# A change to a kernel

A Trainium2 kernel in Tile. Each change is traced through the code before it is run; then its result is given, and at the end why.

## The inputs

The reference program's inputs, by name, type and shape:

~~~text
x: float32 [8, 512, 32, 32]
L0_conv_gn_w: float32 [512]
L0_conv_gn_b: float32 [512]
L0_conv_qkv_w: float32 [1536, 512]
L0_conv_qkv_b: float32 [1536]
L0_conv_proj_w: float32 [512, 512]
L0_conv_proj_b: float32 [512]
L1_conv_gn_w: float32 [512]
L1_conv_gn_b: float32 [512]
L1_conv_wq: float32 [512, 512]
L1_conv_bq: float32 [512]
L1_conv_wk: float32 [512, 512]
L1_conv_bk: float32 [512]
L1_conv_wv: float32 [512, 512]
L1_conv_bv: float32 [512]
L1_conv_wp: float32 [512, 512]
L1_conv_bp: float32 [512]
~~~

## The kernel

This version passes the check below. Parts that the changes do not touch are left out, as marked.

~~~python
import math
from contextlib import ExitStack
import concourse.bass as bass
import concourse.tile as tile
from concourse import bass_isa, mybir
from concourse._compat import with_exitstack
from concourse.masks import make_identity
F32 = mybir.dt.float32
BF = mybir.dt.bfloat16
I32 = mybir.dt.int32
AF = mybir.ActivationFunctionType
ALU = mybir.AluOpType
AX = mybir.AxisListType
P = 128
B, C, HH, WW = 8, 512, 32, 32
T = HH * WW
CC = C // P
NT = T // P
NH = T // 512
HEADS = 8
PAIRS = HEADS // 2
CH = C // HEADS
GS = C // 32
EPS = 1e-5
LEVELS = 255.0
# ... lines 26 to 31 stand in the diff
V_HB = V_QKB + 2 * PAIRS
V_N = V_HB + HEADS
WP0, WQ1, WK1, WV1, WP1, NQ1, NK1, NV1 = range(8)
@with_exitstack
def attn_pair_kernel(
    ctx: ExitStack,
# ... lines 38 to 44 left out
):
    nc = tc.nc
    PSUM = bass.MemoryType.PSUM
    x_v = x.rearrange("b (cc p) h w -> b p cc (h w)", p=P)
    out_v = out.rearrange("b (cc p) h w -> b p cc (h w)", p=P)
    const = ctx.enter_context(tc.tile_pool(name="const", bufs=1))
    small = ctx.enter_context(tc.tile_pool(name="small", bufs=4))
    dram = ctx.enter_context(tc.tile_pool(name="dram", bufs=1, space=bass.MemoryType.DRAM))
# ... lines 53 to 60 left out
    with tc.tile_pool(name="band", bufs=1) as band:
# ... lines 62 to 69 left out
    nc.vector.tensor_scalar(gavg, gavg, 1.0 / GS, None, ALU.mult)
    ident = const.tile([P, P], F32, name="ident")
    make_identity(nc, ident)
    last_mm = [None]
    def mm(*args, **kw):
        ins = nc.tensor.matmul(*args, **kw).ins
# ... lines 76 to 93 stand in the diff
        d = small.tile([P, n], F32, tag=f"gd{n}", name=f"gd_{nm}")
        nc.vector.tensor_sub(d, mv[:, :, 0], ps)
        mean = small.tile([P, n], F32, tag=f"gmean{n}", name=f"gmean_{nm}")
        nc.vector.tensor_copy(mean, ps)
        nc.vector.tensor_mul(d, d, d)
        nc.vector.tensor_add(d, d, mv[:, :, 1])
        yield
        ps2 = bank(f"gps2_{nm}")[:, 0:n]
        mm(ps2, lhsT=gavg, rhs=d, start=True, stop=True)
        rstd = small.tile([P, n], F32, tag=f"grstd{n}", name=f"grstd_{nm}")
        nc.vector.tensor_scalar(rstd, ps2, EPS, None, ALU.add)
        nc.gpsimd.tensor_tensor(rstd, rstd, mhalf[:, 0:n], ALU.pow)
        nc.vector.tensor_mul(rstd, rstd, vec[:, wcol + c0 : wcol + c0 + n])
        for hf in range(NH):
            for i, cc in enumerate(ccs):
                put(hf, lambda i=i, cc=cc, hf=hf: nc.vector.tensor_scalar(
                    dst(cc, hf), src(cc, hf), mean[:, i : i + 1], rstd[:, i : i + 1],
                    ALU.subtract, ALU.mult,
                ))
                if fine and i % 2 == 1:
                    yield
        if not fine:
            yield
    def group_norm(src, dst, wcol, bank, nm):
        for _ in norm_steps(src, dst, wcol, bank, nm):
            pass
    q_d = [[dram.tile([P, T], F32, tag=f"q{b}_{j}", name=f"q_d{b}_{j}") for j in range(PAIRS)]
           for b in range(B)]
    k_d = [[dram.tile([P, T], F32, tag=f"k{b}_{j}", name=f"k_d{b}_{j}") for j in range(PAIRS)]
           for b in range(B)]
    v_d = [dram.tile([P, NT, C], F32, tag=f"v{b}", name=f"v_d{b}") for b in range(B)]
# ... lines 125 to 128 left out
    flag = const.tile([P, 1], I32, name="flag")
    with ExitStack() as fast:
        wts = fast.enter_context(tc.tile_pool(name="wts", bufs=1))
        def pair_ps(name):
            return ps_s.tile([P, 2, 512], F32, tag="s", name=name)
        def av_bank(name):
            return ps_v.tile([P, 512], F32, tag="v", name=name)
        def bank(name):
            return ps_o.tile([P, 512], F32, tag="o", name=name)
# ... lines 138 to 148 stand in the diff
        cut, at = {}, 0
        for name, n in (
            ("qmax", N_MAX), ("kmax", N_MAX), ("vmax", NT * B), ("qmin", B * PAIRS),
            ("kmin", B * PAIRS), ("vmin", NT + (B - 1) * NT // 2),
        ):
            cut[name] = rcs[:, at : at + n]
            at += n
        qmax, kmax, vmax, qmin, kmin, vmin = cut.values()
        rs_d = [dram.tile([4, 512], F32, tag=f"rs{n}", name=f"rs_d{n}") for n in range(B * PAIRS)]
        rs1_d = [dram.tile([4, P], F32, tag=f"rs1{n}", name=f"rs1_d{n}") for n in range(B * NH)]
        def weigh(ps, terms):
            n = len(terms) * CC
            for i, (w, wide) in enumerate(terms):
                for e in range(CC):
                    mm(
# ... lines 164 to 176 left out
        with tc.tile_pool(name="p1w", bufs=1) as p1w, tc.tile_pool(name="p1", bufs=3) as p1, tc.tile_pool(
            name="p1o", bufs=4
        ) as p1o, tc.tile_pool(name="ps_1", bufs=8, space=PSUM) as ps_1:
# ... lines 180 to 184 left out
            col = {n: 0 for n in ("qmax", "kmax", "vmax", "vmin")}
# ... lines 186 to 188 left out
            def load_folded(tag, ij):
                two = l1p.tile([P, 2, CC, C], F32, tag=tag, name=f"wn_{tag}")
# ... lines 191 to 212 left out
            vs = room[:, 0:4, :].rearrange("p s (k n) -> p s k n", k=CC // 2)
# ... lines 214 to 218 left out
            def weight_sums():
                tt = nc.vector.tensor_tensor
# ... lines 221 to 246 left out
            def token_sums(b):
# ... lines 248 to 251 left out
                tt = nc.vector.tensor_tensor
# ... lines 253 to 267 left out
            def qk_block(b, j):
                a, _, c, d = quarters(b)
                t1, t2, t3, t4 = (cs[b][:, i] for i in range(4))
                a11, a12, a22 = wqkv[:, K0, 0:C], wqkv[:, K1, 0:C], wqkv[:, K1, C : 2 * C]
                s1, s2, s3, s4 = ss
# ... lines 273 to 278 left out
                def product(ps, w, r, start):
                    for i in range(CC // 2):
                        mm(
                            ps, lhsT=w[:, i, bass.ts(j, P)], rhs=r[:, i, :],
                            start=start and i == 0, stop=(i == CC // 2 - 1), skip_group_check=True,
                        )
                def keep(dst, bias):
                    nc.scalar.activation(dst, x, AF.Identity, bias=bias)
# ... lines 287 to 316 left out
            def v_block(b, n):
                a, _, c, d = quarters(b)
                t1, t2, t3, t4 = (cs[b][:, i] for i in range(4))
# ... lines 320 to 324 left out
                u = l1p.tile([P, 2, 2, C // 2], F32, tag="rs", name=f"uv_{b}_{n}")
                u4 = l1p.tile([P, 2, C // 2], F32, tag="rs1", name=f"uv4_{b}_{n}")
                v = [p1o.tile([P, 2, C], F32, tag="v2", bufs=3, name=f"v1_{b}_{n}_{i}")
                     for i in range(2)]
                vlo, vhi = vb[:, :, 0 : C // 2], vb[:, :, C // 2 : C]
                def product(ps, h, w, start):
                    for t in range(2):
                        for i in range(CC // 2):
                            mm(
                                ps[:, t, :], lhsT=h[:, i, bass.ts(2 * n + t, P)], rhs=w[:, i, :],
                                start=start and t == 0 and i == 0, stop=(i == CC // 2 - 1), skip_group_check=True,
                            )
# ... lines 337 to 394 left out
            part = norm(0, CC)
# ... lines 396 to 408 left out
            ahead = prepare(1)
            more = weight_sums()
# ... lines 411 to 433 left out
            for t in range(NT):
# ... lines 435 to 445 left out
                vt = p1o.tile([P, 2, C], F32, tag="v2", bufs=3, name=f"v1_0_{t}")[:, 0, :]
# ... lines 447 to 456 left out
            for b in range(1, B):
# ... lines 458 to 461 left out
                ahead = prepare(b + 1) if b + 1 < B else iter(())
                for n in range(2):
                    blocks = (qk_block(b, 2 * n), qk_block(b, 2 * n + 1), v_block(b, n))
# ... lines 465 to 473 left out
        for i, (src, op, sg) in enumerate((
            (qmax, ALU.max, 1.0), (kmax, ALU.max, 1.0), (vmax, ALU.max, 1.0),
            (qmin, ALU.min, -1.0), (kmin, ALU.min, -1.0), (vmin, ALU.min, -1.0),
        )):
            nc.vector.tensor_reduce(ext[:, i : i + 1], src, AX.X, op)
            nc.vector.tensor_scalar(
                ext[:, i : i + 1], ext[:, i : i + 1], sg, 0.0, ALU.mult, ALU.max
# ... lines 481 to 484 left out
        nc.vector.tensor_scalar(scl, scl, 1.0 / LEVELS, 1e-8, ALU.mult, ALU.max)
# ... lines 486 to 488 left out
        nc.vector.tensor_scalar(zp, zp, MAGIC, MAGIC, ALU.add, ALU.subtract)
        nc.vector.tensor_scalar(bhi, zp, -1.0, MAGIC + LEVELS, ALU.mult, ALU.add)
        nc.vector.tensor_scalar(
            esc, scl[:, 0:1], scl[:, 1:2], 1.0 / math.sqrt(CH), ALU.mult, ALU.mult
        )
        ps_s = fast.enter_context(tc.tile_pool(name="ps_s", bufs=2, space=PSUM))
        ps_v = fast.enter_context(tc.tile_pool(name="ps_v", bufs=2, space=PSUM))
        ps_o = fast.enter_context(tc.tile_pool(name="ps_o", bufs=2, space=PSUM))
        qkp = fast.enter_context(tc.tile_pool(name="qkp", bufs=2))
        ptp = fast.enter_context(tc.tile_pool(name="ptp", bufs=6))
# ... lines 499 to 506 stand in the diff
            nc.vector.tensor_scalar(dst, raw, bhi[:, i : i + 1], MAGIC, ALU.min, ALU.subtract)
        HALF = (slice(0, CH), slice(CH, P))
        QUAD = P // 4
        def row_sums(accs, bank, nm):
            sm = bank(f"sm_{nm}")
            n = accs[0].shape[-1]
            for i, acc in enumerate(accs):
                mm(
                    sm[i * QUAD : (i + 1) * QUAD, 0:n], lhsT=ones[:, 0:QUAD], rhs=acc,
                    start=True, stop=True,
                )
            return sm[:, 0:n]
        def inverse(sm, rows, at, scratch, nm):
            nc.scalar.copy(rows, sm)
            k = rows.shape[-1] // QUAD
            spread = small.tile([P, 16], F32, tag="spread", name=f"spread_{nm}")[:, 0:k]
            nc.sync.dma_start(
                spread, rows[0:P:QUAD, :].rearrange("r (p k) -> r p k", k=k)
            )
            def rest():
                r = rcs[:, at : at + k]
                nc.vector.reciprocal(r, spread)
                nc.sync.dma_start(scratch.rearrange("r (p k) -> (r p) k", k=k), r)
            return rest
        ao = {}
# ... lines 532 to 550 stand in the diff
        def later(name, delay, work):
            if alone:
                work()
            else:
                chores.append((name, now + delay, work))
        def chore(passed=1):
            nonlocal now
            now += passed
            for i, (_, due, work) in enumerate(chores):
                if due <= now:
                    del chores[i]
                    work()
                    break
        def settle(what):
            while True:
                i = next((i for i, c in enumerate(chores) if c[0] == what), None)
                if i is None:
                    break
                chores.pop(i)[2]()
        def attention():
            units = [(b, j, hf, s) for b in range(B) for j in range(PAIRS) for hf in range(NH)
                     for s in range(NT)]
            pairs = {}
            pairs[0, 0] = load_pair(0, 0)
            pts, accs, avs = {}, {}, {}
            def scores(u, wait=False):
# ... lines 577 to 581 left out
                st = pair_ps(f"st_{nm}_{s}")
# ... lines 583 to 587 left out
                pt = ptp.tile([P, 2, 512], F32, tag="p", name=f"pt_{nm}_{s}")
# ... lines 589 to 593 left out
                    accs[b, j, hf] = accp.tile([P, 2, 512], F32, tag="acc", name=f"acc_{nm}")
                acc = accs[b, j, hf]
                first = pts[u - 1] if s == 1 else acc
# ... lines 597 to 600 left out
            def weighted(u):
# ... lines 602 to 604 left out
                pt = pts.pop(u)
# ... lines 606 to 610 left out
            def finish(b, j, hf):
                nm = f"{b}_{j}"
                if hf == 0:
                    ao[b, j] = aop.tile([P, NH, 512], F32, tag="ao", name=f"ao_{nm}")
                aot = ao[b, j]
                nc.scalar.copy(aot[:, hf, :], avs.pop((b, j, hf)))
                if hf == 0:
                    return
                sm = row_sums(
                    [accs[b, j, h][:, i, :] for h in range(NH) for i in range(2)], av_bank, nm
                )
                for h in range(NH):
                    del accs[b, j, h]
                rs = l1p.tile([P, NH, 512], F32, tag="rs", name=f"rs_{nm}")
                n = b * PAIRS + j
                rest = inverse(sm, rs[:, 0, :], n * 16, rs_d[n], nm)
                def divide():
                    nc.vector.scalar_tensor_tensor(aot, aot, scl[:, 2:3], rs, ALU.mult, ALU.mult)
                def spread():
                    rest()
                    for h in range(NH):
                        for i, r in enumerate(HALF):
                            m = 2 * h + i
                            nc.sync.dma_start(
                                rs[r, h, :], rs_d[n][m : m + 1, :].partition_broadcast(CH)
                            )
                    later("ao", 5, divide)
                later("ao", 4, spread)
# ... lines 639 to 644 left out
            for u in range(0, len(units), 4):
                b, j, hf, s = units[u]
                settle("sum")
                if hf == 0 and s == 0:
                    n = b * PAIRS + j + 1
                    if n < B * PAIRS:
                        pairs[divmod(n, PAIRS)] = load_pair(*divmod(n, PAIRS))
# ... lines 652 to 657 left out
                for n in range(2):
                    if n == late:
                        weighted(u + 2)
                        weighted(u + 3)
                        if s == NT - 4:
                            finish(b, j, hf)
                    if n == 0 and u + 4 < len(units):
                        scores(u + 6, wait=True)
                        scores(u + 7, wait=True)
# ... lines 667 to 673 stand in the diff
                for oc in range(CC):
                    dma(
                        xts[b][:, oc, bass.ts(hf, 512)], x_v[b, :, oc, bass.ts(hf, 512)]
                    )
        def load_wp(b, dma):
# ... lines 679 to 693 stand in the diff
                    ps = bank(f"pj_{b}_{hf}_{oc}")
                    for cc in range(CC):
                        mm(
                            ps, lhsT=wp0[:, cc, bass.ts(oc, P)], rhs=ao[b, cc][:, hf, :],
                            start=(cc == 0), stop=(cc == CC - 1),
                        )
                    xx = xts[b][:, oc, bass.ts(hf, 512)]
# ... lines 701 to 710 stand in the diff
        tt = nc.vector.tensor_tensor
        def quarters(b, hf):
            return [
# ... lines 714 to 720 stand in the diff
                if hf == 0:
# ... lines 722 to 728 stand in the diff
                    )
                    for hf in range(NH):
                        h11, h12, h21, h22 = quarters(b, hf)
                        t1, t2, t4 = (sums[b][:, i, hf] for i in range(3))
                        for args in (
                            (t1, h12, h11), (h12, h22, h12), (t2, h22, t1), (t4, h21, t2)
                        ):
                            put(hf, lambda args=args: tt(*args, ALU.subtract))
                yield
        def inverse1(b, hf, acc):
            nm = f"l1_{b}_{hf}"
            sm = row_sums([acc[:, bass.ts(i, P)] for i in range(4)], bank, nm)
            rs = l1p.tile([P, 512], F32, tag="rs1", name=f"rs1_{b}_{hf}")
            n = b * NH + hf
            inverse(sm, rs[:, 0:P], NR0 + n * 4, rs1_d[n], nm)()
            nc.sync.dma_start(
# ... lines 745 to 759 stand in the diff
            keep(0, x)
            yield 1
            product(1, y, True)
            add(0, y)
            yield 2
            product(2, x, False)
            keep(1, x)
            yield 3
            product(3, y, True)
            yield 4
            product(4, x, False)
# ... lines 771 to 778 stand in the diff
            yield 7
        def kept(nm, spare=False):
# ... lines 781 to 812 stand in the diff
            r11, r21, r22, v1, v2, v3, v4 = rights
            spare = b == B - 1 and n == 1
            u = kept(nm, spare)
            return seven(
                nm,
                ((h11, r11), (h21, r21), (t2, v2), (t1, v3), (h3, v1), (t4, r22), (h22, v4)),
                lambda n, ps: nc.scalar.copy(u[n], ps),
                whole,
                lambda n, ps: add(n, ps, u[n]),
                av_bank if spare else bank,
            )
        def v_block2(b, n, vt):
            (w11, _), (w21, w22), (v1, v2), (v3, v4) = (
                [t[:, i] for i in range(2)] for t in wms[b]
            )
            def part(row, col):
                m = n * NT // 2 + 2 * row
                return vt[:, m : m + 2, col * 256 : (col + 1) * 256]
            return from_tokens(
                f"v2ps_{b}_{n}", b, n, (w11, w21, w22, v1, v2, v3, v4),
# ... lines 833 to 936 stand in the diff
            def wa_rows(e):
                return wa[:, e // 2 : e // 2 + 3 : 2, e % 2, :]
            def wm_rows(e):
                return wm[e // 2][:, :, e % 2, :]
            for rows, lw, rw in ((wa_rows, NQ1, NK1), (wm_rows, NV1, WP1)):
                for e in range(CC):
                    ps = bank(f"fold_{lw}_{e}")
                    for d in range(CC):
                        mm(
# ... lines 946 to 948 left out
                    nc.scalar.copy(rows(e), ps.rearrange("p (a n) -> p a n", a=2))
                    yield 4.0
            wide = l1p.tile([P, 3, CC, P], F32, tag="g", name="wide")
            for i, col in enumerate((V_GN1B, V_BQ, V_BV)):
                widen(wide[:, i], col)
# ... lines 954 to 956 left out
            for i, (dst, w, w2) in enumerate(
                ((gb, wa_rows, plain(NK1)), (ob, wm_rows, plain(WP1)))
            ):
                ps = bank(f"fold_b{i}")
                yield from weigh(ps, ((w, wide[:, 0]), (w2, wide[:, 1 + i])))
                by_channel(dst, ps)
            nc.vector.tensor_add(ob, ob, vec[:, V_BP : V_BP + CC])
            a11, a12, a21, a22, s1, s2, s4 = (wa[:, i] for i in range(7))
            tt(s1, a21, a22, ALU.add)
            tt(s2, s1, a11, ALU.subtract)
            tt(a21, a11, a21, ALU.subtract)
            tt(s4, a12, s2, ALU.subtract)
            (m11, m12), (m21, m22), (v1, v2), (v3, v4) = ([t[:, i] for i in range(2)] for t in wm)
            tt(v1, m11, m12, ALU.subtract)
            tt(v2, m22, v1, ALU.subtract)
            tt(v3, m22, m12, ALU.add)
            tt(v4, m21, v2, ALU.subtract)
# ... lines 974 to 988 stand in the diff
        F_FOLD = 4.0 * (8 + 4)
        F_FIRST = 12.0
        pos, done = 0.0, 0
        dense = True
        def advance():
            nonlocal pos, done
            step = next(att, None)
            pos, done = (math.inf, B) if step is None else (pos + step[0], step[1])
        def others():
            steps = None
            for b in range(B):
                if steps is None:
                    yield from project(b)
                    steps = norm1(b)
                steps = yield from layer1(b, steps)
# ... lines 1004 to 1012 left out
        for _ in range(LEAD):
# ... lines 1014 to 1027 left out
):
    nc = tc.nc
    PSUM = bass.MemoryType.PSUM
    const = ctx.enter_context(tc.tile_pool(name="gconst", bufs=1))
    small = ctx.enter_context(tc.tile_pool(name="gsmall", bufs=4))
# ... lines 1033 to 1035 left out
    t4 = ctx.enter_context(tc.tile_pool(name="t4", bufs=5))
    rawp = ctx.enter_context(tc.tile_pool(name="graw", bufs=2))
    ptp = ctx.enter_context(tc.tile_pool(name="gptp", bufs=4))
# ... lines 1039 to 1041 left out
    def bank(name):
        return ps_a.tile([P, 512], F32, tag="a", name=name)
# ... lines 1044 to 1053 left out
    for i, src in enumerate((rcp, bhi)):
# ... lines 1055 to 1063 left out
    def quant_qk(g):
        b, h = divmod(g, HEADS)
        j, o = divmod(h, 2)
        rows = slice(o * CH, (o + 1) * CH)
        raw = rawp.tile([P, T], F32, tag="raw", name=f"grqk_{g}")
# ... lines 1069 to 1078 left out
        ps = big_ps(f"gsm_{g}_{t}")
        for hf in range(NH):
# ... lines 1081 to 1096 left out
        for hf in range(NH):
# ... lines 1098 to 1108 left out
    def quant_v(b):
        vq[b] = act.tile([P, NT, HEADS, CH + 1], F32, tag="v", name=f"vq_{b}")
        nc.gpsimd.memset(vq[b][:, :, :, CH : CH + 1], 1.0)
        for t in range(0, NT, 2):
            raw = rawp.tile([P, 2, C], F32, tag="raw", name=f"grv_{b}_{t}")
# ... lines 1114 to 1120 left out
    def head(g, ao):
# ... lines 1122 to 1127 left out
        pts = {}
        def step_av(s):
            pt = pts.pop(s)
# ... lines 1131 to 1138 left out
        for s in range(NT):
# ... lines 1140 to 1148 left out
            pts[s] = ptp.tile([P, T], F32, tag="p", name=f"gpt_{g}_{s}")
# ... lines 1150 to 1157 left out
        un = t4.tile([P, T], F32, tag="t4", name=f"un_{g}")
        for hf in range(NH):
            nc.scalar.copy(un[0 : CH + 1, bass.ts(hf, 512)], av[hf][0 : CH + 1, :])
        sums = small.tile([P, NT], F32, tag="sums", name=f"sums_{g}")
        nc.sync.dma_start(sums, un[CH : CH + 1, :].rearrange("o (p j) -> o p j", j=NT))
        rs = small.tile([P, NT], F32, tag="rs", name=f"grs_{g}")
        nc.vector.reciprocal(rs, sums)
        nc.vector.tensor_scalar(rs, rs, scl[:, 2:3], None, ALU.mult)
        bc = t4.tile([P, T], F32, tag="t4", name=f"bc_{g}")
# ... lines 1167 to 1170 left out
    def project(w, src, xt, bcol, hf, nm):
        for oc in range(CC):
            ps = bank(f"{nm}_{hf}_{oc}")
            for cc in range(CC):
                nc.tensor.matmul(
                    ps,
                    lhsT=wres[:, w, cc, bass.ts(oc, P)],
                    rhs=src[:, cc, :],
                    start=(cc == 0),
                    stop=(cc == CC - 1),
                )
            xs_ = xt[:, oc, bass.ts(hf, 512)]
            nc.vector.scalar_tensor_tensor(
                xs_, ps, vec[:, bcol + oc : bcol + oc + 1], xs_, ALU.add, ALU.add
            )
# ... lines 1186 to 1192 left out
        for cc in range(CC):
# ... lines 1194 to 1198 left out
        for w, dst, bcol in ((WK1, kt, V_BK), (WQ1, qt, V_BQ)):
# ... lines 1200 to 1213 left out
        vt = act.tile([P, NT, C], F32, tag="v", name=f"gv2_{b}")
# ... lines 1215 to 1246 left out
        rows = [softmax_rows(n) for n in range(half)]
        for hf in range(NH):
# ... lines 1249 to 1281 left out
        ao = act.tile([P, CC, T], F32, tag="ah", name=f"gao_{b}")
        for h in range(HEADS):
            head(b * HEADS + h, ao)
        for hf in range(NH):
# ... lines 1286 to 1288 left out
_OUT = ((B, C, HH, WW), "float32")
# ... lines 1290 to 1323 left out
    arrays, args = {}, []
# ... lines 1325 to 1334 left out
~~~

## The check

Each version is built for the chip and then run in the instruction-level simulator with its race detector on. The run must end, and the outputs must be finite and agree with the reference within bounds. A version can fail by a data race, a semaphore race, a deadlock, NaN or inf, wrong values, a read of memory that it has not written, or a refusal by the build. The simulator fills memory that was never written with NaN and refuses most reads of bytes that still belong to an earlier tile. Tile gives a tile its slot at its first write; tiles of one tag take their slots in the order in which the code first writes them, while other ready work may be reordered; a deadlock over slots is found when the kernel is built.

## Change 1, to the kernel above

~~~diff
--- before.py
+++ after.py
@@ -26,6 +26,7 @@
 MAGIC = 1.5 * 2.0**23
 SM1 = 1.0 / math.sqrt(C)
 RS_LO, RS_HI = 1e-30, 1e20
+ALIKE = 8.0
 LEAD = 3
 IN_ORDER = mybir.DependencyInfo(mybir.DependencyClass.NoSync, mybir.DependencyReason.DATA)
 V_GN0W, V_GN0B, V_PB0, V_GN1W, V_GN1B, V_BQ, V_BK, V_BP, V_BV, V_QKB = range(0, 40, 4)
@@ -76,18 +77,25 @@
         if last_mm[0] is not None:
             tc.add_manual_dep(ins, last_mm[0].name, IN_ORDER, reason="order")
         last_mm[0] = ins
+    def stat_tiles(n, nm):
+        return (
+            small.tile([P, n, NH, 6], F32, tag=f"gst{n}", name=f"gst_{nm}"),
+            small.tile([P, n, 2], F32, tag=f"gmv{n}", name=f"gmv_{nm}"),
+        )
+    def aggregate(mv, st, i):
+        nc.vector.bn_aggr(mv[:, i, :], st[:, i, :, :].rearrange("p a s -> p (a s)"))
     def norm_steps(
-        src, dst, wcol, bank, nm, ccs=range(CC), fine=False, put=lambda hf, work: work()
+        src, dst, wcol, bank, nm, ccs=range(CC), fine=False, put=lambda hf, work: work(), mv=None
     ):
         n, c0 = len(ccs), ccs[0]
-        st = small.tile([P, n, NH, 6], F32, tag=f"gst{n}", name=f"gst_{nm}")
-        mv = small.tile([P, n, 2], F32, tag=f"gmv{n}", name=f"gmv_{nm}")
-        for i, cc in enumerate(ccs):
-            for hf in range(NH):
-                nc.vector.bn_stats(st[:, i, hf, :], src(cc, hf))
-            nc.vector.bn_aggr(mv[:, i, :], st[:, i, :, :].rearrange("p a s -> p (a s)"))
-            if fine and i + 1 < n:
-                yield
+        if mv is None:
+            st, mv = stat_tiles(n, nm)
+            for i, cc in enumerate(ccs):
+                for hf in range(NH):
+                    nc.vector.bn_stats(st[:, i, hf, :], src(cc, hf))
+                aggregate(mv, st, i)
+                if fine and i + 1 < n:
+                    yield
         yield
         ps = bank(f"gps_{nm}")[:, 0:n]
         mm(ps, lhsT=gavg, rhs=mv[:, :, 0], start=True, stop=True)
@@ -138,11 +146,11 @@
         wa = wts.tile([P, 7, CC // 2, C // 2], F32, name="wa")
         gb = wts.tile([P, CC], F32, name="gb")
         ob = wts.tile([P, CC], F32, name="ob")
-        raw_p = fast.enter_context(tc.tile_pool(name="raw", bufs=3))
+        raw_p = fast.enter_context(tc.tile_pool(name="raw", bufs=2))
         l1p = fast.enter_context(tc.tile_pool(name="l1p", bufs=1))
         wm_d = [dram.tile([P, 2, CC // 2, C // 2], F32, tag=f"wm{n}", name=f"wm_d{n}") for n in range(4)]
-        x1_d = [[[dram.tile([P, 512], F32, tag=f"x1_{b}_{oc}_{hf}", name=f"x1_d{b}_{oc}_{hf}")
-                  for hf in range(NH)] for oc in range(CC)] for b in range(B)]
+        x1_d = [[[dram.tile([P, 2, 512], F32, tag=f"x1_{b}_{r}_{hf}", name=f"x1_d{b}_{r}_{hf}")
+                  for hf in range(NH)] for r in range(2)] for b in range(B)]
         NR0, NR1 = B * PAIRS * 16, B * NH * 4
         rcs = l1p.tile([P, NR0 + NR1], F32, name="rcs")
         N_MAX = PAIRS * B * NH
@@ -499,8 +507,9 @@
         accp = fast.enter_context(tc.tile_pool(name="accp", bufs=3))
         aop = fast.enter_context(tc.tile_pool(name="aop", bufs=5))
         l2p = fast.enter_context(tc.tile_pool(name="l2p", bufs=1))
-        xp = fast.enter_context(tc.tile_pool(name="xp", bufs=4))
-        ptp1 = fast.enter_context(tc.tile_pool(name="ptp1", bufs=5))
+        xp = fast.enter_context(tc.tile_pool(name="xp", bufs=3))
+        ptp1 = fast.enter_context(tc.tile_pool(name="ptp1", bufs=2))
+        kept_u = l2p.tile([P, 3, 2, 256], F32, name="kept_u")
         def quant(raw, dst, i):
             nc.vector.tensor_scalar(raw, raw, rcp[:, i : i + 1], MAGIC, ALU.mult, ALU.add)
         def quant2(raw, dst, i):
@@ -532,19 +541,25 @@
         def load_pair(b, j):
             nm = f"{b}_{j}"
             raws = []
-            for i, src in enumerate((q_d[b][j], k_d[b][j], v_d[b][:, :, bass.ts(j, P)])):
+            def fetch(i, src):
                 raw = raw_p.tile([P, T], F32, tag="raw", name=f"raw_{nm}_{i}")
                 nc.sync.dma_start(
                     raw if i < 2 else raw.rearrange("p (t d) -> p t d", t=NT), src
                 )
                 raws.append(raw)
+            fetch(0, q_d[b][j])
+            fetch(1, k_d[b][j])
             qt = qkp.tile([P, T], BF, tag="q", name=f"q_{nm}")
             kt = qkp.tile([P, T], BF, tag="k", name=f"k_{nm}")
             vt = qkp.tile([P, NT, P], F32, tag="v", name=f"v_{nm}")
             todo = (qt, kt, vt.rearrange("p t d -> p (t d)"))
             for i in range(3):
+                if i == 2:
+                    later("quant", 8, lambda: fetch(2, v_d[b][:, :, bass.ts(j, P)]))
                 for step in (quant, quant2):
-                    later("quant", 4 + 2 * i, lambda i=i, step=step: step(raws[i], todo[i], i))
+                    later(
+                        "quant", (4, 6, 12)[i], lambda i=i, step=step: step(raws[i], todo[i], i)
+                    )
             return qt, kt, vt
         chores = []
         now = 0
@@ -667,7 +682,7 @@
                 chore(0)
                 last = (j, hf, s) == (PAIRS - 1, NH - 1, NT - 4)
                 yield 6.0 + (hf == NH - 1 and s == NT - 4), b + last
-        xts, sums, wms, wps = {}, {}, {}, {}
+        xts, sums, wms, wps, mvs = {}, {}, {}, {}, {}
         def load_x2(b, dma):
             xts[b] = l1p.tile([P, CC, T], F32, tag="h", name=f"h2_{b}")
             for hf in range(NH):
@@ -679,15 +694,18 @@
             wps[b] = l2p.tile([P, CC, C], F32, tag="sums", name=f"wp0_{b}")
             dma(wps[b], w_sq[WP0])
         def wm_tiles(b):
-            wms[b] = [
-                ptp1.tile([P, 2, CC // 2, C // 2], F32, tag="p1", name=f"wm_{b}_{n}") for n in range(4)
+            two = [
+                ptp1.tile([P, 4, CC // 2, C // 2], F32, tag="p1", name=f"wm_{b}_{n}")
+                for n in range(2)
             ]
+            wms[b] = [t[:, i : i + 2] for t in two for i in (0, 2)]
             return wms[b]
         def load_wm(b):
             for t, src in zip(wm_tiles(b), wm_d):
                 nc.scalar.dma_start(t, src)
-        def project(b):
+        def project(b, bank=bank):
             settle("ao")
+            st, mvs[b] = stat_tiles(CC, f"b{b}")
             wp0 = wps.pop(b)
             for hf in range(NH):
                 for oc in range(CC):
@@ -701,10 +719,13 @@
                     nc.vector.scalar_tensor_tensor(
                         xx, ps, vec[:, V_PB0 + oc : V_PB0 + oc + 1], xx, ALU.add, ALU.add
                     )
-                    nc.sync.dma_start(x1_d[b][oc][hf], xx)
+                    nc.vector.bn_stats(st[:, oc, hf, :], xx)
+                    if hf == NH - 1:
+                        aggregate(mvs[b], st, oc)
+                    nc.sync.dma_start(x1_d[b][oc // 2][hf][:, oc % 2, :], xx)
                     chore(2)
-                    if (hf, oc) in ((0, 1), (1, 0)):
-                        yield 1
+                if hf + 1 < NH:
+                    yield 1
             for k in [k for k in ao if k[0] == b]:
                 del ao[k]
         K0, K1 = slice(0, CC // 2), slice(CC // 2, CC)
@@ -714,7 +735,7 @@
                 xts[b][:, k, hf * 512 + i * 256 : hf * 512 + (i + 1) * 256]
                 for k in (K0, K1) for i in range(2)
             ]
-        def norm1(b):
+        def norm1(b, bank=bank):
             def at(cc, hf):
                 return xts[b][:, cc, bass.ts(hf, 512)]
             def put(hf, work):
@@ -722,7 +743,9 @@
                     work()
                 else:
                     later("h", 0, work)
-            for n, _ in enumerate(norm_steps(at, at, V_GN1W, bank, f"b{b}", put=put)):
+            for n, _ in enumerate(norm_steps(
+                at, at, V_GN1W, bank, f"b{b}", put=put, mv=mvs[b]
+            )):
                 if n == 2:
                     sums[b] = l2p.tile(
                         [P, 3, NH, CC // 2, 256], F32, tag="sums", name=f"sums2_{b}"
@@ -745,15 +768,16 @@
                 rs, rs1_d[n].rearrange("(o r) n -> o (r n)", o=1).partition_broadcast(P)
             )
             return rs
-        def seven(nm, pairs, keep, whole, add, bank=bank):
+        def seven(nm, pairs, keep, whole, add, bank=bank, third=None):
             x, y = (bank(f"{nm}_{i}").rearrange("p (t n) -> p t n", t=2) for i in range(2))
             def product(n, ps, start):
                 left, right = pairs[n]
+                k = left.shape[1]
                 for t in range(2):
-                    for i in range(CC // 2):
+                    for i in range(k):
                         mm(
                             ps[:, t, :], lhsT=left[:, i, bass.ts(t, P)], rhs=right[:, i, :],
-                            start=start and t == 0 and i == 0, stop=(i == CC // 2 - 1),
+                            start=start and t == 0 and i == 0, stop=(i == k - 1),
                             skip_group_check=True,
                         )
             product(0, x, True)
@@ -771,8 +795,13 @@
             keep(2, x)
             add(2, y)
             yield 5
-            product(5, x, False)
-            whole(x)
+            if third is None:
+                product(5, x, False)
+                whole(x)
+            else:
+                z = third(f"{nm}_2").rearrange("p (t n) -> p t n", t=2)
+                product(5, z, True)
+                add(3, z)
             yield 6
             product(6, y, False)
             add(1, y)
@@ -781,32 +810,43 @@
             if spare:
                 two = [ptp.tile([P, 2, 512], F32, tag="p", name=f"kept_{nm}_{i}") for i in range(2)]
                 return [t[:, i, :].rearrange("p (t n) -> p t n", t=2) for t in two for i in range(2)]
-            u = l2p.tile([P, 3, 2, 256], F32, tag="kept", name=f"kept_{nm}")
-            return [u[:, i] for i in range(3)]
+            return [kept_u[:, i] for i in range(3)]
+        def slots(gq):
+            return [gq[:, i] for i in (0, 3, 1, 5, 4, 2, 6)]
         def a_block(b, hf, gq):
             h11, h3, h21, h22 = quarters(b, hf)
             t1, t2, t4 = (sums[b][:, i, hf] for i in range(3))
             a11, a12, s3, a22, s1, s2, s4 = (wa[:, i] for i in range(7))
-            u = kept(f"a_{b}_{hf}")
+            spare = done >= B
+            u = kept(f"a_{b}_{hf}", spare)
+            g11, g12, g21, g22, v1, v2, v4 = slots(gq)
             def biased(dst, ps, row):
                 for t in range(2):
                     e = 2 * row + t
                     nc.scalar.activation(
                         dst[:, t, :], ps[:, t, :], AF.Identity, bias=gb[:, e : e + 1]
                     )
-            yield from seven(
+            def keep(n, ps):
+                biased(u[n], ps, min(n, 1))
+                if spare and n == 2:
+                    biased(u[3], ps, 0)
+            for step in seven(
                 f"g_{b}_{hf}",
                 ((a11, h11), (a12, h21), (s2, t2), (s3, h3), (s1, t1), (s4, h22), (a22, t4)),
-                lambda n, ps: biased(u[n], ps, min(n, 1)),
-                lambda ps: biased(gq[:, 1], ps, 0),
-                lambda n, ps: tt(gq[:, (0, 2, 3)[n]], ps, u[n], ALU.add),
-            )
-            g11, g12, g21, g22, v1, v2, v4 = (gq[:, i] for i in range(7))
-            for args in (
-                (v1, g11, g12, ALU.subtract), (g12, g22, g12, ALU.add),
-                (v2, g22, v1, ALU.subtract), (v4, g21, v2, ALU.subtract),
+                keep, lambda ps: biased(g12, ps, 0),
+                lambda n, ps: tt((g11, g21, g22, g12)[n], ps, u[n], ALU.add),
+                third=av_bank if spare else None,
             ):
-                later(f"g{hf}", 0, lambda args=args: tt(*args))
+                if step >= 6:
+                    for args in (
+                        (v1, g11, g12, ALU.subtract), (g12, g22, g12, ALU.add),
+                        (v2, g22, v1, ALU.subtract),
+                    ) if step == 6 else ((v4, g21, v2, ALU.subtract),):
+                        if hf == 0:
+                            later("g", 0, lambda args=args: tt(*args))
+                        else:
+                            tt(*args)
+                yield step
         def from_tokens(nm, b, n, rights, whole, add):
             h11, h3, h21, h22 = quarters(b, n)
             t1, t2, t4 = (sums[b][:, i, n] for i in range(3))
@@ -833,104 +873,193 @@
                 lambda ps: nc.scalar.copy(part(0, 1), ps),
                 lambda i, ps, u: tt(part(*((0, 0), (1, 0), (1, 1))[i]), ps, u, ALU.add),
             )
-        def s_block(b, hf, n, gq, pts):
-            g11, v3, g21, g22, v1, v2, v4 = (gq[:, i] for i in range(7))
-            pts[n] = [
-                ptp1.tile([P, 2, 512], F32, tag="p1", name=f"p2_{b}_{hf}_{n}_{i}") for i in range(2)
-            ]
+        def s_block(b, hf, n, gq, pts, gather):
+            g11, v3, g21, g22, v1, v2, v4 = slots(gq)
+            pts[n] = ptp1.tile([P, NT // 2, 512], F32, tag="p1", name=f"p2_{b}_{hf}_{n}")
             def part(row, col):
-                return pts[n][row][:, :, col * 256 : (col + 1) * 256]
+                return pts[n][:, 2 * row : 2 * row + 2, col * 256 : (col + 1) * 256]
             def exp(dst, src):
                 nc.scalar.activation(dst, src, AF.Exp, scale=SM1)
             def add(i, ps, u):
                 dst = part(*((0, 0), (1, 0), (1, 1))[i])
                 tt(dst, ps, u, ALU.add)
                 exp(dst, dst)
+                if i == 1:
+                    gather(pts[n], 1)
+            def whole(ps):
+                exp(part(0, 1), ps)
+                gather(pts[n], 0)
             return from_tokens(
-                f"s2_{b}_{hf}_{n}", b, n, (g11, g21, g22, v1, v2, v3, v4),
-                lambda ps: exp(part(0, 1), ps), add,
-            )
+                f"s2_{b}_{hf}_{n}", b, n, (g11, g21, g22, v1, v2, v3, v4), whole, add
+            )
+        def o_run(b, hf, vt, vs, ps_, pts, acc, rx, between):
+            a11, s3, a12, a22 = (
+                vt[:, m * NT // 2 : (m + 1) * NT // 2, r * 256 : (r + 1) * 256]
+                for m, r in ((0, 0), (0, 1), (1, 0), (1, 1))
+            )
+            s1, s2, s4 = (vs[:, i] for i in range(3))
+            b11, t3, b21, b22 = (
+                pts[m][:, :, c * 256 : (c + 1) * 256] for m in range(2) for c in range(2)
+            )
+            t1, t2, t4 = ps_
+            nm = f"o2_{b}_{hf}"
+            spare = done >= B
+            u = kept(nm, spare)
+            rs = None
+            at = ((0, 0), (1, 0), (1, 1), (0, 1))
+            res = {}
+            def add(n, ps):
+                res[n] = u[3] if spare and n == 2 else u[2] if n == 3 else u[n]
+                tt(res[n], ps, u[2] if n == 3 else u[n], ALU.add)
+            def scale(c, col):
+                w = rs[:, col * 256 : (col + 1) * 256].rearrange("p (o n) -> p o n", o=1)
+                tt(*([c] + list(bass.broadcast_tensor_aps(c, w))), ALU.mult)
+            def put(row, col, c):
+                r = rx[row, col]
+                for t in range(2):
+                    e = 2 * row + t
+                    nc.vector.scalar_tensor_tensor(
+                        r[:, t, :], c[:, t, :], ob[:, e : e + 1], r[:, t, :], ALU.add, ALU.add
+                    )
+                c0 = hf * 512 + col * 256
+                nc.sync.dma_start(out_v[b, :, 2 * row : 2 * row + 2, c0 : c0 + 256], r)
+            def whole(ps):
+                scale(ps, 1)
+                put(0, 1, ps)
+            def finish(n):
+                row, col = at[n]
+                later("o", 0, lambda: scale(res[n], col))
+                later("o", 0, lambda: put(row, col, res[n]))
+            final = b == B - 1
+            for step in seven(
+                nm,
+                ((a11, b11), (a12, b21), (s2, t2), (s3, t3), (s1, t1), (s4, b22), (a22, t4)),
+                lambda n, ps: nc.scalar.copy(u[n], ps), whole, add,
+                third=av_bank if spare else None,
+            ):
+                if step == (3 if final else 2):
+                    settle("acc")
+                    rs = inverse1(b, hf, acc)
+                    yield 1
+                if step == 4:
+                    if not final:
+                        finish(0)
+                    yield from between[0]()
+                elif step == 5:
+                    if not final:
+                        finish(2)
+                    yield from between[1]()
+                    yield 1
+                elif step == 6:
+                    for n in ((0, 2, 3) if final else (3,) if spare else ()):
+                        finish(n)
+                    settle("o")
+                    yield from between[2]()
+                    if final and hf == NH - 1:
+                        check_sums()
+                    if (1, 0) not in rx:
+                        load_x1(b, hf, 1, 0, rx)
+                if step != 6:
+                    chore(2)
+            finish(1)
+            settle("o")
+        def load_x1(b, hf, row, col, rx, pool=None):
+            nm = f"x1_{b}_{hf}_{row}_{col}"
+            if pool is None:
+                t = xp.tile([P, 2, 256], F32, tag="x", name=nm)
+            else:
+                t = pool.tile([P, NH, 512], F32, tag="ao", name=nm)[:, 0, :].rearrange(
+                    "p (t n) -> p t n", t=2
+                )
+            rx[row, col] = t
+            nc.scalar.dma_start(t, x1_d[b][row][hf][:, :, col * 256 : (col + 1) * 256])
         def run(*blocks):
             for steps in zip(*blocks):
                 if steps[0] == 5:
                     yield 1
-                elif steps[0] != 6:
+                if len(blocks) > 1 and steps[0] == 6:
+                    for _ in range(3):
+                        chore(0)
+                elif steps[0] not in (5, 6):
                     chore()
         def layer1(b, steps):
             for _ in steps:
                 yield -1
             if b > 0:
                 load_wm(b)
-            ahead = None
             alike = [range(NH)] if b == B - 1 else [range(n, n + 1) for n in range(NH)]
-            gq = [None] * NH
             def a_run(hf):
-                gq[hf] = l1p.tile([P, 7, CC // 2, 256], F32, tag="g", name=f"g_{b}_{hf}")
-                yield from run(a_block(b, hf, gq[hf]))
-            yield from a_run(0)
+                gq = l1p.tile([P, 7, CC // 2, 256], F32, tag="g", name=f"g_{b}_{hf}")
+                yield from run(a_block(b, hf, gq))
+                return gq
+            gq = yield from a_run(0)
             vt = l1p.tile([P, NT, C], F32, tag="v", name=f"v2_{b}")
             for ns in alike:
                 if NH - 1 in ns:
                     settle("h")
                 yield from run(*(v_block2(b, n, vt) for n in ns))
             del wms[b]
+            vs = l2p.tile([P, 3, NT // 2, 256], F32, tag="vsum", name=f"vsum_{b}")
+            s1, s2, s4 = (vs[:, i] for i in range(3))
+            a11, a21, a12, a22 = (
+                vt[:, m * NT // 2 : (m + 1) * NT // 2, r * 256 : (r + 1) * 256]
+                for m in range(2) for r in range(2)
+            )
+            for args in (
+                (s1, a21, a22, ALU.add), (s2, s1, a11, ALU.subtract),
+                (a21, a11, a21, ALU.subtract), (s4, a12, s2, ALU.subtract),
+            ):
+                later("v", 0, lambda args=args: tt(*args))
+            settle("g")
+            ahead = None
             for hf in range(NH):
-                settle(f"g{hf}")
-                rx = [xp.tile([P, 512], F32, tag="x", name=f"x1_{b}_{hf}_{dc}") for dc in range(CC)]
-                for dc in range(CC):
-                    nc.scalar.dma_start(rx[dc], x1_d[b][dc][hf])
+                last = hf == NH - 1
+                if last:
+                    gq = yield from a_run(1)
+                rx = {}
+                for row, col in ((0, 0), (1, 1), (0, 1)):
+                    load_x1(b, hf, row, col, rx)
                 acc = l1p.tile([P, 512], F32, tag="acc1", name=f"acc1_{b}_{hf}")
-                pts = {}
+                pts, rows = {}, []
+                def gather(pt, row, acc=acc, rows=rows):
+                    for i in range(2):
+                        rows.append(pt[:, 2 * row + i, :])
+                        if len(rows) > 1:
+                            two = rows[0] if len(rows) == 2 else acc, rows[-1]
+                            later("acc", 0, lambda two=two: tt(acc, *two, ALU.add))
+                ps_ = [
+                    gq[:, i : i + 2].rearrange("p s k n -> p (s k) n") for i in (0, 2, 4)
+                ]
+                t1, t2, t4 = ps_
                 for ns in alike:
-                    yield from run(*(s_block(b, hf, n, gq[hf], pts) for n in ns))
-                    p = [t[:, i, :] for n in ns for t in pts[n] for i in range(2)]
-                    if 0 in ns:
-                        p[:2] = [p[:2]]
-                    for t in p:
-                        two = t if isinstance(t, list) else (acc, t)
-                        later("acc", 0, lambda acc=acc, two=two: tt(acc, *two, ALU.add))
-                p = [t[:, i, :] for n in range(NH) for t in pts[n] for i in range(2)]
-                last = hf == NH - 1
+                    yield from run(*(s_block(b, hf, n, gq, pts, gather) for n in ns))
+                    if ns[0] == 0:
+                        (p11, p12) = (pts[0][:, :, c * 256 : (c + 1) * 256] for c in range(2))
+                        later("p", 0, lambda t1=t1, p11=p11, p12=p12: tt(t1, p12, p11, ALU.subtract))
+                p21, p22 = (pts[1][:, :, c * 256 : (c + 1) * 256] for c in range(2))
+                settle("p")
+                tt(t2, p22, t1, ALU.subtract)
+                settle("acc")
+                tt(p12, p22, p12, ALU.subtract)
+                tt(t4, p21, t2, ALU.subtract)
                 if last and b + 1 < B:
                     load_wp(b + 1, nc.scalar.dma_start)
                     load_x2(b + 1, nc.scalar.dma_start)
-                rs = None
-                tail = b == B - 2 and last
-                for dc in range(CC):
-                    if not last and dc == 2:
-                        yield from a_run(1)
-                    if tail and dc == 2:
-                        yield from project(b + 1)
-                        ahead = norm1(b + 1)
+                if done >= B:
+                    load_x1(b, hf, 1, 0, rx, aop)
+                settle("v")
+                between = [lambda: iter(())] * 3
+                if b == B - 2 and last:
+                    def first():
+                        nonlocal ahead
+                        yield from project(b + 1, av_bank)
+                        ahead = norm1(b + 1, av_bank)
                         next(ahead)
-                    elif tail and dc == 3:
+                    def more():
                         next(ahead)
-                    ps = bank(f"o2_{b}_{hf}_{dc}")
-                    for m in range(NT):
-                        mm(
-                            ps, lhsT=vt[:, m, bass.ts(dc, P)], rhs=p[m],
-                            start=(m == 0), stop=(m == NT - 1),
-                        )
-                        if m == NT // 2 - 1:
-                            if rs is None:
-                                settle("acc")
-                                rs = inverse1(b, hf, acc)
-                                yield 1
-                            chore(2)
-                            if tail and dc == CC - 1:
-                                next(ahead, None)
-                            if b == B - 1 and last and dc == 2:
-                                check_sums()
-                    nc.vector.tensor_mul(ps, ps, rs)
-                    nc.vector.scalar_tensor_tensor(
-                        rx[dc], ps, ob[:, dc : dc + 1], rx[dc], ALU.add, ALU.add
-                    )
-                    nc.sync.dma_start(out_v[b, :, dc, bass.ts(hf, 512)], rx[dc])
-                    chore(2)
-                    if last and dc == 2:
-                        yield 1
-            if ahead is not None:
-                next(ahead, None)
+                        yield from ()
+                    between = [first, more, more]
+                yield from o_run(b, hf, vt, vs, ps_, pts, acc, rx, between)
             return ahead
         def fold():
             wm = wm_tiles(0)
@@ -974,15 +1103,22 @@
             for t, dst in zip(wm, wm_d):
                 nc.sync.dma_start(dst, t)
         def check_sums():
-            bad = small.tile([P, 1], F32, tag="bad", name="bad")
+            bad = small.tile([P, 3], F32, tag="bad", name="bad")
             ge = raw_p.tile([P, T], F32, tag="raw", name="ge")[:, 0 : NR0 + NR1]
             nc.vector.tensor_scalar(ge, rcs, RS_HI, None, ALU.is_le)
             nc.vector.scalar_tensor_tensor(ge, rcs, RS_LO, ge, ALU.is_ge, ALU.mult)
-            nc.vector.tensor_reduce(bad, ge, AX.X, ALU.min)
-            nc.vector.tensor_scalar(bad, bad, -1.0, 1.0, ALU.mult, ALU.add)
-            alls = small.tile([P, 1], F32, tag="alls", name="alls")
+            nc.vector.tensor_reduce(bad[:, 0:1], ge, AX.X, ALU.min)
+            nc.vector.tensor_scalar(bad[:, 0:1], bad[:, 0:1], -1.0, 1.0, ALU.mult, ALU.add)
+            nc.vector.tensor_reduce(bad[:, 1:2], rcs[:, NR0:], AX.X, ALU.max)
+            nc.vector.tensor_reduce(bad[:, 2:3], rcs[:, NR0:], AX.X, ALU.min, negate=True)
+            alls = small.tile([P, 3], F32, tag="alls", name="alls")
             nc.gpsimd.partition_all_reduce(alls, bad, P, bass_isa.ReduceOp.max)
-            nc.vector.tensor_copy(flag, alls)
+            nc.vector.scalar_tensor_tensor(
+                alls[:, 1:2], alls[:, 2:3], ALIKE, alls[:, 1:2], ALU.mult, ALU.add
+            )
+            nc.vector.tensor_scalar(alls[:, 1:2], alls[:, 1:2], 0.0, None, ALU.is_gt)
+            nc.vector.tensor_max(alls[:, 0:1], alls[:, 0:1], alls[:, 1:2])
+            nc.vector.tensor_copy(flag, alls[:, 0:1])
         alone = True
         att = attention()
         A_IMAGE = PAIRS * (NH * NT * 1.5 + 1.0)
~~~

### Trace

1. The hunks in order.
 - Constants: `ALIKE = 8.0`.
 - `norm_steps`: statistics may arrive as `mv`; new `stat_tiles` and `aggregate`, tags `gst4`, `gmv4`.
 - `raw_p` 3 to 2 slots; `x1_d` becomes 2 x NH tiles of `[P, 2, 512]` per image.
 - `xp` 4 to 3, `ptp1` 5 to 2 with bigger tiles, and a persistent `kept_u`.
 - `load_pair`: the V load is deferred to a chore.
 - `wm_tiles`: two 8 KiB tiles, four views.
 - `project`, `norm1`: a `bank` argument; bn_stats inside project.
 - `seven`: any depth k, optional `third` bank.
 - `a_block`: slots reordered by `slots(gq)`.
 - `s_block`: one `[P, 4, 512]` tile, with `gather`.
 - New `o_run`, `load_x1`; `run` and `layer1` reworked; `vsum` tag of 12 KiB.
 - `check_sums`: three columns.

2. Space. `raw` falls 4 KiB (one `[P, 1024]` F32), `xp` 2 KiB, `ptp1` 4 KiB (5 x 4 to 2 x 8). `kept` becomes `kept_u`, 6 KiB either way. `vsum` adds 12 KiB. Net growth is about 2 KiB. The total cannot be formed because pools are left out.

3. `load_pair`. Is `raws[2]` read before `fetch` fills it? `fetch(2, ...)` is queued at delay 8, after the four quant chores of i = 0 and 1, and the quants of i = 2 at delay 12. `chore` takes the first due entry and the list keeps that order, as does `settle("quant")`. With two `raw` slots, the third tile waits on the first one's reads, which were queued earlier. Closed.

4. `wm_tiles`. `t[:, i : i + 2]` for i in (0, 2) gives four `[P, 2, 2, 256]` views, the shape of `wm_d`. The two slots of `p1` next go to `p2_*_0` and `p2_*_1`, after `v_block2` has read the weights. They then go to the next half or image, after `o_run` has read them. Closed.

5. `project` writes `x1_d[b][oc // 2][hf][:, oc % 2, :]`. `load_x1` reads `[b][row][hf][:, :, col * 256 ...]`, so row 1 covers oc 2 and 3. Both writes precede the read in code. `st` for oc gets hf 0 and then hf 1, and `aggregate` runs at hf 1. Closed.

6. Slots of `gq`. `slots` gives g11=0, g12=3, g21=1, g22=5, v1=4, v2=2, v4=6. `ps_` lays t1 over 0 and 1, that is g11 and g21. Does `later("p", 0, ... tt(t1, ...))` overwrite g11 or g21 while `s_block(n=1)` still needs them? Block 0 queues one "acc" chore at step 6 and two at step 7, ahead of "p". `run` pops one at step 7, one after block 1's step 1 and one after its step 2. So "p" cannot be popped before step 3. g11 and g21 are read by products 0 and 1, issued by then. Closed for queued mode; for the last image "p" is queued after both blocks.

7. Algebra of `o_run`. `seven` makes x = P0, then P0+P2, then P0+P2+P4 and, without `third`, P0+P2+P4+P5; y = P1, then P3, then P3+P6. With s1 = a21+a22, s2 = s1-a11, s3 = a11-a21 (written over a21) and s4 = a12-s2, and with t1 = p12-p11, t2 = p22-t1, t3 = p22-p12 and t4 = p21-t2, the four results are the Winograd ones. `settle("acc")` precedes the overwrite of `p12`, so the row sums read the true exponentials. In the `spare` case `add(2)` goes to u[3] and `add(3)` reads u[2] afterwards. Closed.

8. PSUM banks of `o_run`. The pools are `ps_s` bufs=2 of `[P, 2, 512]` F32 (4 banks), `ps_v` bufs=2 and `ps_o` bufs=2. That is 8 banks, the Trainium skill's PSUM page's full count per partition. `seven` is called without `bank`, so its default holds: `x, y = (bank(f"{nm}_{i}")...)` are both of tag "o". For b = 0, hf = 0:
 - product 0 is the first write of x: slot 1 of "o";
 - step 1: `chore(2)`;
 - product 1 is the first write of y: slot 2 of "o"; `add(0, y)`;
 - step 2: `if step == (3 if final else 2):` holds, so `settle("acc")` and `rs = inverse1(b, hf, acc)` run.

9. What does `inverse1` allocate? Its line, which no hunk touches, is `sm = row_sums([acc[:, bass.ts(i, P)] for i in range(4)], bank, nm)`. Here `bank` is the enclosing function, `ps_o.tile([P, 512], F32, tag="o", ...)`. `row_sums` does `sm = bank(f"sm_{nm}")` and writes it at once with `mm(sm[...], lhsT=ones[:, 0:QUAD], ...)`. This is a third live tile of "o" with two slots.

10. Can x or y be free by then? x is next written by `product(2, x, False)`, then `product(4, x, False)` and `product(5, x, False)`, and read by `keep(1, x)`, `keep(2, x)` and `whole(x)`. y is written by `product(3, y, True)` and `product(6, y, False)`, and read by `add(2, y)` and `add(1, y)`. A slot is released only after all accesses of its tile, so both stay held to step 5 at least. In the old loop one output bank plus `sm` made two, which fitted.

11. Could the scheduler put those products ahead of the `sm` matmul? `mm` chains every matmul to the previous one: `tc.add_manual_dep(ins, last_mm[0].name, IN_ORDER, ...)`. Product 2 is created after the `sm` matmuls, so it must follow them. The `sm` matmul waits for a slot of "o"; that slot waits for products 2 to 6; those wait for the `sm` matmul. The cycle is closed without regard to timing.

12. Does `spare` help? `third=av_bank if spare else None` moves only product 5; x and y remain in "o". The final image calls `inverse1` at step 3, with x and y equally live. Every `o_run` has the cycle.

13. Remaining places. `project(b + 1, av_bank)` and `norm1(b + 1, av_bank)` inside `o_run` avoid "o" for this very shortage. `check_sums` writes columns 0 to 2 of `bad` before `partition_all_reduce` reads them. `a_block` with `spare` writes u[3] before `add(3, z)` reads it. The driver's pacing lines are left out, so whether attention is finished by `project(B - 1)` stays unsettled.

14. Weighing. The data paths traced close. The slot cycle is met at the first `o_run` on every schedule, and a slot deadlock is found when the kernel is built. The forecast is a deadlock over the two "o" banks, with `sm_l1_0_0` as the waiting tile.

Verdict before the run: it deadlocks (chance of passing: 4 in 100).

### Result

The version deadlocked.

~~~text
DeadlockException: Deadlock detected!
Tile h2_1_4577 (needed by I-4578, InstDMACopy from kernel.py::690) is waiting for a slot of tag 'h' of pool 'l1p' (bufs=1); all of that tag's slots are held by h2_0_3058.
Tile x1_0_0_1_0_4287 (needed by I-4288, InstDMACopy from kernel.py::975) is waiting for a slot of tag 'x' of pool 'xp' (bufs=3); all of that tag's slots are held by x1_0_0_0_0_3940, x1_0_0_0_1_3944, x1_0_0_1_1_3942.
Tile wp0_1_4575 (needed by I-4576, InstDMACopy from kernel.py::695) is waiting for a slot of tag 'sums' of pool 'l2p' (bufs=1); all of that tag's slots are held by sums2_0_3638.
Tile q_2_1_4521 (needed by I-4652, InstTensorScalarPtr from kernel.py::516) is waiting for a slot of tag 'q' of pool 'qkp' (bufs=2); all of that tag's slots are held by q_1_3_3815, q_2_0_4167.
Tile raw_2_1_2_4672 (needed by I-4673, InstDMACopy from kernel.py::546) is waiting for a slot of tag 'raw' of pool 'raw' (bufs=2); all of that tag's slots are held by raw_2_1_0_4517, raw_2_1_1_4519.
Tile k_2_1_4522 (needed by I-4663, InstTensorScalarPtr from kernel.py::516) is waiting for a slot of tag 'k' of pool 'qkp' (bufs=2); all of that tag's slots are held by k_1_3_3816, k_2_0_4168.
Tile sm_l1_0_0_4144 (needed by I-4145, InstMatmult from kernel.py::76) is waiting for a slot of tag 'o' of pool 'ps_o' (bufs=2); all of that tag's slots are held by o2_0_0_0_4123, o2_0_0_1_4124.
If the tiles on a line above must be live at the same time, raise bufs= for their tag or give some of them another tag.
  line 1467, in kernel: with _tile.TileContext(nc) as tc:
~~~

## Trying a fix

Steps 8 to 11 of the trace found this fault: sm_l1_0_0_4144, needed by I-4145, waits for tag 'o' of pool ps_o (bufs=2), held by x and y, o2_0_0_0_4123 and o2_0_0_1_4124. inverse1 has to take its bank from av_bank.

~~~diff
--- before.py
+++ after.py
@@ -761,5 +761,5 @@
         def inverse1(b, hf, acc):
             nm = f"l1_{b}_{hf}"
-            sm = row_sums([acc[:, bass.ts(i, P)] for i in range(4)], bank, nm)
+            sm = row_sums([acc[:, bass.ts(i, P)] for i in range(4)], av_bank, nm)
             rs = l1p.tile([P, 512], F32, tag="rs1", name=f"rs1_{b}_{hf}")
             n = b * NH + hf
~~~

Tag "o" then holds only x and y during seven. Attention likely keeps one open accumulator in "v", so sm takes the other slot, and inverse copies it out at once, without needing a later matmul. In spare runs z comes after sm, at product 5. The PSUM total stays at 8 banks. The risks are a second live "v" tile in left-out lines, and a fault in o_run that the deadlock hid. Chance of passing: 83 in 100.

The patched version passed the check.

The patched version passes, in the simulator and not on a chip. The run confirms that `av_bank` can supply `sm` in every `o_run`, and that the move brings out no further fault. It does not isolate the other hunks. The fault is cured for the check, with the whole change kept. Given up is a free slot of "v": `sm` now competes there with attention's tiles. That attention holds one open accumulator was a guess at left-out lines, marked likely. No other printed place needs mending.

## Why change 1 failed

The deciding rule, that a slot is released only after its tile's last access, is Tile's; the fixed order of the matmuls is the code's. Before the change, the output loop in `layer1` called the same `inverse1` while it held only one output bank, `ps`, so two slots of "o" were enough.

On a chip. The build stops while the instructions are being ordered, so no program exists and nothing reaches a chip.

The trace in hindsight. The trace reached the real cause; steps 8 to 11 decided it and hold. Step 2's net growth of 2 KiB recounts as 12 less 10. Step 6 rests on queued work, since the lines that change `alone` are left out, and step 13 left the driver's pacing open. The patched version passes the check with both, and with the space total that step 2 could not form. Step 12's claim for the final image was never run by itself. No second fault showed.

To carry over. When a loop that held one PSUM tile is replaced by one that keeps two accumulators live, count, at each helper called between their first write and last use, the tiles of the same tag that must be live together, and compare with `bufs`. If matmuls are chained in code order, no reordering can free a slot whose tile a later matmul still has to write.
